# Input streaming for the embedding lookup: variable-size x loads into a tile-granular SBUF ring, a new pool of landing semaphores, and fewer is_set buffers

A Trainium2 kernel in raw Bass, reviewed for correctness before it was run.

## The reference

~~~python
import numpy as np
import jax
import jax.numpy as jnp
def _softmax(x, axis=-1):
    return jax.nn.softmax(x, axis=axis)
def _gelu(x):
    return jax.nn.gelu(x, approximate=True)
def _silu(x):
    return jax.nn.silu(x)
def _sigmoid(x):
    return jax.nn.sigmoid(x)
def _layernorm(x, axis=-1, eps=1e-05):
    m = jnp.mean(x, axis=axis, keepdims=True)
    v = jnp.var(x, axis=axis, keepdims=True)
    return (x - m) / jnp.sqrt(v + eps)
def _scatter_add(tgt, idx, src, axis=0):
    return tgt.at[idx].add(src)
def _segment_sum(src, seg, n):
    return jax.ops.segment_sum(src, seg, n)
kernel_name = 'mk_rec_standalone_d1_rec_r8_ec5f32'
def setup_inputs(seed: int=0):
    np.random.seed(seed)
    _w = jnp.asarray
    def _rec_inputs():
        import jax
        import jax.numpy as jnp
        _rk = jax.random.key(seed)
        r_x0 = jax.random.bernoulli(jax.random.fold_in(_rk, 1), 1e-05, (1024, 12500)).astype(jnp.float32)
        r_x1 = jax.random.bernoulli(jax.random.fold_in(_rk, 2), 2e-05, (1024, 6250)).astype(jnp.float32)
        r_x2 = jax.random.bernoulli(jax.random.fold_in(_rk, 3), 5e-05, (1024, 2500)).astype(jnp.float32)
        r_x3 = jax.random.bernoulli(jax.random.fold_in(_rk, 4), 0.0001, (1024, 1250)).astype(jnp.float32)
        r_x4 = jax.random.bernoulli(jax.random.fold_in(_rk, 5), 0.0002, (1024, 625)).astype(jnp.float32)
        r_x5 = jax.random.bernoulli(jax.random.fold_in(_rk, 6), 0.0005, (1024, 250)).astype(jnp.float32)
        r_x6 = jax.random.bernoulli(jax.random.fold_in(_rk, 7), 0.001, (1024, 1000)).astype(jnp.float32)
        r_x7 = jax.random.bernoulli(jax.random.fold_in(_rk, 8), 0.002, (1024, 500)).astype(jnp.float32)
        r_x8 = jax.random.bernoulli(jax.random.fold_in(_rk, 9), 0.005, (1024, 200)).astype(jnp.float32)
        r_x9 = jax.random.bernoulli(jax.random.fold_in(_rk, 10), 0.01, (1024, 100)).astype(jnp.float32)
        return (r_x0, r_x1, r_x2, r_x3, r_x4, r_x5, r_x6, r_x7, r_x8, r_x9)
    r_x0, r_x1, r_x2, r_x3, r_x4, r_x5, r_x6, r_x7, r_x8, r_x9 = _rec_inputs()
    def _L0_rec_setup():
        import jax, jax.numpy as jnp
        import numpy as np
        VOCABS = [12500, 6250, 2500, 1250, 625, 250, 1000, 500, 200, 100]
        BATCH = 1024
        EMB_DIM = 64
        key = jax.random.key(seed)
        inp = {}
        for i, v in enumerate(VOCABS):
            key, k_idx, k_w = jax.random.split(key, 3)
            idx = jax.random.randint(k_idx, (BATCH,), 0, v)
            inp[f'x{i}'] = jax.nn.one_hot(idx, v, dtype=jnp.float32)
            inp[f'w{i}'] = jax.random.normal(k_w, (v, EMB_DIM), dtype=jnp.float32) * 0.05
        return inp
    _L0_rec_all = _L0_rec_setup()
    _L0_rec_in = {k: v for k, v in _L0_rec_all.items() if k in ('w0', 'w1', 'w2', 'w3', 'w4', 'w5', 'w6', 'w7', 'w8', 'w9')}
    del _L0_rec_all
    return {'r_x0': r_x0, 'r_x1': r_x1, 'r_x2': r_x2, 'r_x3': r_x3, 'r_x4': r_x4, 'r_x5': r_x5, 'r_x6': r_x6, 'r_x7': r_x7, 'r_x8': r_x8, 'r_x9': r_x9, 'L0_rec_w0': _L0_rec_in['w0'], 'L0_rec_w1': _L0_rec_in['w1'], 'L0_rec_w2': _L0_rec_in['w2'], 'L0_rec_w3': _L0_rec_in['w3'], 'L0_rec_w4': _L0_rec_in['w4'], 'L0_rec_w5': _L0_rec_in['w5'], 'L0_rec_w6': _L0_rec_in['w6'], 'L0_rec_w7': _L0_rec_in['w7'], 'L0_rec_w8': _L0_rec_in['w8'], 'L0_rec_w9': _L0_rec_in['w9']}
def reference(r_x0, r_x1, r_x2, r_x3, r_x4, r_x5, r_x6, r_x7, r_x8, r_x9, L0_rec_w0, L0_rec_w1, L0_rec_w2, L0_rec_w3, L0_rec_w4, L0_rec_w5, L0_rec_w6, L0_rec_w7, L0_rec_w8, L0_rec_w9):
    import jax
    import jax.numpy as jnp
    def _L0_rec_ref(x0, x1, x2, x3, x4, x5, x6, x7, x8, x9, w0, w1, w2, w3, w4, w5, w6, w7, w8, w9):
        import jax, jax.numpy as jnp
        import numpy as np
        VOCABS = [12500, 6250, 2500, 1250, 625, 250, 1000, 500, 200, 100]
        BATCH = 1024
        EMB_DIM = 64
        xs = [x0, x1, x2, x3, x4, x5, x6, x7, x8, x9]
        ws = [w0, w1, w2, w3, w4, w5, w6, w7, w8, w9]
        embs = [jnp.dot(x, w) for x, w in zip(xs, ws)]
        emb_sum = embs[0]
        q_emb = jnp.dot(xs[0] ** 2, ws[0] ** 2)
        for i in range(1, len(xs)):
            emb_sum = emb_sum + embs[i]
            q_emb = q_emb + jnp.dot(xs[i] ** 2, ws[i] ** 2)
        fm_ans = 0.5 * (emb_sum ** 2 - q_emb)
        return jnp.concatenate([fm_ans] + embs, axis=-1)
    y = _L0_rec_ref(r_x0, r_x1, r_x2, r_x3, r_x4, r_x5, r_x6, r_x7, r_x8, r_x9, L0_rec_w0, L0_rec_w1, L0_rec_w2, L0_rec_w3, L0_rec_w4, L0_rec_w5, L0_rec_w6, L0_rec_w7, L0_rec_w8, L0_rec_w9)
    return y
_drawn_inputs = setup_inputs
def setup_inputs(seed=0):
    import zlib
    import numpy as np
    out = dict(_drawn_inputs(seed))
    spreads = {}
    factors = {}
    for name, (base, spread) in spreads.items():
        noise = np.random.default_rng([zlib.crc32(name.encode()), seed]).standard_normal(out[name].shape)
        drawn = base * np.exp(spread * noise) if base else spread * noise
        out[name] = jnp.asarray(drawn.astype(out[name].dtype))
    for name, factor in factors.items():
        out[name] = (out[name] * factor).astype(out[name].dtype)
    return out
~~~

## The kernel before

This version passed the check below.

~~~python
from contextlib import ExitStack
import concourse.bass as bass
from concourse import mybir
ALU = mybir.AluOpType
ACT = mybir.ActivationFunctionType
F32 = mybir.dt.float32
F32R = mybir.dt.float32r
U32 = mybir.dt.uint32
U8 = mybir.dt.uint8
I32 = mybir.dt.int32
P = 128
D = 64
BATCH = 1024
NB = BATCH // P
HALF = BATCH // 2
VOCABS = [12500, 6250, 2500, 1250, 625, 250, 1000, 500, 200, 100]
NT = len(VOCABS)
TILES = [-(-v // P) for v in VOCABS]
TAIL = [-(-(v - P * (tiles - 1)) // 16) * 16 for v, tiles in zip(VOCABS, TILES)]
FULL = [2, 2, 2, 2]
ORDER = [
    (8, [[1, 1]]),
    (9, [[1]]),
    (5, [[1, 1]]),
    (4, [[2, 2, 1]]),
    (7, [[2, 1, 1]]),
    (3, [[2, 2, 2], [2, 1, 1]]),
    (2, [FULL, [2, 2, 2], [2, 2, 1, 1]]),
    (1, [FULL] * 6 + [[1]]),
    (0, [FULL] * 12 + [[1, 1]]),
    (6, [[2, 2, 2, 1, 1]]),
]
LAST = ORDER[-1][0]
CHUNK = max(FULL)
GROUP = sum(FULL)
SLOTS = 8
SETS = 5
WHOLES = 3
PAIRS = 4
AHEAD = 3
COPY_AFTER, TURN_AFTER, ADD_AFTER = 2, 3, 5
PROBE = 1.0 + 2.0 ** -20
class Chunk:
    def __init__(self, k, table, tile, n, at):
        self.k, self.table, self.tile, self.n, self.at = k, table, tile, n, at
        self.slot, self.turn = k % SLOTS, k // SLOTS
        self.tail = tile + n == TILES[table]
        self.rows = TAIL[table] if TILES[table] == 1 else P
        self.group = None
class Group:
    def __init__(self, g, place, table, tile, sizes, k):
        self.g, self.place, self.table, self.tile = g, place, table, tile
        self.tiles, self.whole, self.pair = sum(sizes), g % WHOLES, g % PAIRS
        self.chunks, at = [], 0
        for n in sizes:
            self.chunks.append(Chunk(k + len(self.chunks), table, tile + at, n, at))
            at += n
        for chunk in self.chunks:
            chunk.group = self
        self.end = k + len(sizes)
        self.before = P - TAIL[table] if self.chunks[-1].tail and TILES[table] > 1 else 0
        self.loads = 1 + (self.tiles > 1) + 1 if self.before else 1
def plan():
    groups, k = [], 0
    for n, (table, lists) in enumerate(ORDER):
        tile = 0
        for sizes in lists:
            groups.append(Group(len(groups), n, table, tile, sizes, k))
            k, tile = groups[-1].end, tile + sum(sizes)
        assert tile == TILES[table] and lists[-1][-1] == 1
    return groups
GROUPS = plan()
CHUNKS = [chunk for group in GROUPS for chunk in group.chunks]
NGROUPS, NCHUNKS = len(GROUPS), len(CHUNKS)
G_ORDER = [9] + [t for t in range(NT) if t != 9]
BEGIN = [min(g.chunks[0].k for g in GROUPS if g.place == n) for n in range(NT)]
END = [max(g.end for g in GROUPS if g.place == n) for n in range(NT)]
W_LOADS = [sum(other.loads for other in GROUPS[:group.g + 1] if other.whole == group.whole)
           for group in GROUPS]
FLAG_MAX = P * NCHUNKS * CHUNK * BATCH
def due(k, after):
    return [n for n in range(NT - 1) if min(END[n] - 1 + after, NCHUNKS - 1) == k]
def rec_kernel(nc, xs, ws, out):
    x_dram = [x[0:P * (n - 1)].rearrange("(p t) b -> p (t b)", p=P) if n > 1 else None
              for n, x in zip(TILES, xs)]
    x_end = [x[max(P * (n - 2) + rows, 0):P * (n - 1) + rows] for n, rows, x in zip(TILES, TAIL, xs)]
    w_dram = [w.rearrange("(p t) d -> p (t d)", p=P) for w in ws]
    with ExitStack() as ctx:
        def sb(name, shape, dt):
            return ctx.enter_context(nc.sbuf_tensor(name, shape, dt))
        def sem(name):
            return ctx.enter_context(nc.semaphore(name))
        sums = ctx.enter_context(nc.psum_tensor("sums", [P, NB, 512], F32))
        x_ring = sb("x_ring", [P, SLOTS * CHUNK * BATCH], F32)
        is_set = [sb(f"is_set{i}", [P, CHUNK * BATCH], F32R) for i in range(SETS)]
        is_one = [sb(f"is_one{i}", [P, CHUNK * BATCH], U8) for i in range(2)]
        one_counts = sb("one_counts", [P, NCHUNKS], F32)
        set_counts = sb("set_counts", [P, NCHUNKS], F32)
        odd_counts = sb("odd_counts", [P, NCHUNKS + 1], F32)
        odd_total = sb("odd_total", [P, 1], F32)
        odd_flag = sb("odd_flag", [1, 1], I32)
        ones = sb("ones", [P, P], F32)
        identity = sb("identity", [P, P], F32)
        probe = sb("probe", [P, 1], F32)
        probe_high = sb("probe_high", [P, 1], F32R)
        whole = [sb(f"whole{i}", [P, 2, GROUP, D], F32) for i in range(WHOLES)]
        high = [sb(f"high{i}", [P, GROUP, 2 * D], F32R) for i in range(PAIRS)]
        low = [sb(f"low{i}", [P, GROUP, 2 * D], F32R) for i in range(PAIRS)]
        turned = [sb(f"turned{i}", [P, BATCH], F32) for i in range(2)]
        total = sb("total", [P, NB, 2, D], F32)
        results = sb("results", [P, NT + 1, NB, D], F32)
        g_weights = sb("g_weights", [P, 2, D], F32)
        w_landed = [sem(f"w_landed{i}") for i in range(WHOLES)]
        x_landed = [sem(f"x_landed{s}") for s in range(SLOTS)]
        x_multiplied = sem("x_multiplied")
        ones_counted = sem("ones_counted")
        set_counted = sem("set_counted")
        squared = sem("squared")
        high_ready = sem("high_ready")
        probe_ready = sem("probe_ready")
        parts_ready = sem("parts_ready")
        constants = sem("constants")
        unit_ready = sem("unit_ready")
        sums_copied = sem("sums_copied")
        sums_turned = sem("sums_turned")
        emb_copied = sem("emb_copied")
        added = sem("added")
        squared_sum = sem("squared_sum")
        fm_ready = sem("fm_ready")
        odd_compared = sem("odd_compared")
        odd_ready = sem("odd_ready")
        odd_summed = sem("odd_summed")
        flag_ready = sem("flag_ready")
        stored = sem("stored")
        gx_landed = sem("gx_landed")
        gw_landed = sem("gw_landed")
        gz_landed = sem("gz_landed")
        gx_ready = sem("gx_ready")
        g_multiplied = sem("g_multiplied")
        g_added = sem("g_added")
        g_chain = sem("g_chain")
        g_done = sem("g_done")
        block = ctx.enter_context(nc.Block())
        def in_slot(slot, elements):
            at = slot * CHUNK * BATCH
            return x_ring[:, at:at + elements]
        def x_of(chunk):
            return in_slot(chunk.slot, chunk.n * BATCH)[0:chunk.rows]
        def part_of(group, part):
            return part[group.pair][:, 0:group.tiles, :].rearrange("p t (m d) -> p m t d", m=2)
        def summing(n, half):
            return 2 * (n % 2) + half
        def turning(n):
            at = 4 + 2 * (n % 2)
            return sums[:, at:at + 2, :].rearrange("p a (b m d) -> p (a b) m d", m=2, d=D)
        halves = (slice(0, NB // 2), slice(NB // 2, NB))
        @block.sync
        def _(sp):
            for chunk in CHUNKS:
                if chunk.k >= SLOTS:
                    sp.wait_ge(ones_counted, chunk.k - SLOTS + 1)
                    sp.wait_ge(set_counted, chunk.k - SLOTS + 1)
                at = chunk.tile * BATCH
                sp.dma_start(x_of(chunk),
                             x_end[chunk.table] if chunk.tail else
                             x_dram[chunk.table][:, at:at + chunk.n * BATCH]
                             ).then_inc(x_landed[chunk.slot], 16)
            for n, (t, _) in enumerate(ORDER[:-1]):
                sp.wait_ge(emb_copied, n + 1)
                sp.dma_start(out[t + 1], results[:, t + 1, :, :]).then_inc(stored, 16)
            sp.wait_ge(fm_ready, 1)
            sp.dma_start(out[0], results[:, 0, :, :]).then_inc(stored, 16)
            sp.wait_ge(flag_ready, 1)
            odd = sp.value_load(odd_flag[0:1, 0:1], min_val=0, max_val=FLAG_MAX)
            sp.wait_ge(stored, 16 * (NT + 1))
            with sp.If(odd != 0):
                base = zeros = 0
                for t in G_ORDER:
                    end, rows = TILES[t] - 1, TAIL[t]
                    if end:
                        with sp.Fori(0, end) as i:
                            sp.wait_ge(g_multiplied, base + i + 1)
                            sp.dma_start(in_slot(0, BATCH), x_dram[t][:, bass.ds(i * BATCH, BATCH)]
                                         ).then_inc(gx_landed, 16)
                            sp.dma_start(g_weights[:, 0, :], w_dram[t][:, bass.ds(i * D, D)]
                                         ).then_inc(gw_landed, 16)
                    sp.wait_ge(g_multiplied, base + end + 1)
                    sp.dma_start(in_slot(0, BATCH)[0:x_end[t].shape[0]], x_end[t]).then_inc(gx_landed, 16)
                    w_end, before = w_dram[t][:, end * D:TILES[t] * D], P - rows if end else 0
                    if before:
                        sp.dma_start(g_weights[0:before, 0, :], w_end[rows:P]).then_inc(gz_landed, 16)
                        zeros += 1
                        sp.wait_ge(gz_landed, 16 * zeros)
                    sp.dma_start(g_weights[before:P, 0, :], w_end[0:P - before]).then_inc(gw_landed, 16)
                    base += TILES[t]
                sp.wait_ge(g_done, 1)
                for n in range(NT + 1):
                    sp.dma_start(out[n], results[:, n, :, :]).then_inc(stored, 16)
                sp.wait_ge(stored, 2 * 16 * (NT + 1))
        @block.scalar
        def _(act):
            def load_w(group):
                if group.g >= WHOLES:
                    act.wait_ge(parts_ready, group.g - WHOLES + 1)
                at, w, landed = group.tile * D, w_dram[group.table], w_landed[group.whole]
                straight = group.tiles - 1 if group.before else group.tiles
                if straight:
                    act.dma_start(whole[group.whole][:, 0, 0:straight, :], w[:, at:at + straight * D]
                                  ).then_inc(landed, 16)
                if group.before:
                    before, rows = group.before, P - group.before
                    end = whole[group.whole][:, 0, straight, :]
                    w_end = w[:, at + straight * D:at + group.tiles * D]
                    act.dma_start(end[before:P], w_end[0:rows]).then_inc(landed, 16)
                    act.dma_start(end[0:before], w_end[rows:P]).then_inc(landed, 16)
            def square(group):
                act.wait_ge(w_landed[group.whole], 16 * W_LOADS[group.g])
                w = whole[group.whole][:, :, 0:group.tiles, :]
                nc.scalar.activation(w[:, 1], w[:, 0], ACT.Square).then_inc(squared, 1)
            def count_set(chunk):
                act.wait_ge(x_landed[chunk.slot], 16 * (chunk.turn + 1))
                if chunk.k >= SETS:
                    act.wait_ge(x_multiplied, chunk.k - SETS + 1)
                nc.scalar.activation(
                    is_set[chunk.k % SETS][0:chunk.rows, 0:chunk.n * BATCH],
                    x_of(chunk).bitcast(U32), ACT.Sign,
                    accum_out=set_counts[0:chunk.rows, chunk.k:chunk.k + 1]).then_inc(set_counted, 1)
            def copy_sums(n):
                act.wait_ge(x_multiplied, END[n])
                if n >= 2:
                    act.wait_ge(sums_turned, n - 1)
                at = summing(n, 0)
                nc.scalar.activation(turned[n % 2][:, :].rearrange("p (a b) -> p a b", a=2),
                                     sums[:, at:at + 2, :], ACT.Copy).then_inc(sums_copied, 1)
            def copy_emb(n, t):
                act.wait_ge(sums_turned, n + 1)
                nc.scalar.activation(results[:, t + 1, :, :], turning(n)[:, :, 0, :], ACT.Copy
                                     ).then_inc(emb_copied, 1)
            for group in GROUPS[:AHEAD]:
                load_w(group)
            act.wait_ge(constants, 4)
            for group in GROUPS[:AHEAD - 1]:
                square(group)
            for group in GROUPS:
                for c, chunk in enumerate(group.chunks):
                    count_set(chunk)
                    if c == min(1, len(group.chunks) - 1):
                        if group.g + AHEAD < NGROUPS:
                            load_w(GROUPS[group.g + AHEAD])
                    if c == min(2, len(group.chunks) - 1) and group.g + AHEAD - 1 < NGROUPS:
                        square(GROUPS[group.g + AHEAD - 1])
                    for n in due(chunk.k, COPY_AFTER):
                        copy_sums(n)
                    for n in due(chunk.k, ADD_AFTER):
                        copy_emb(n, ORDER[n][0])
            n = NT - 1
            act.wait_ge(x_multiplied, END[n])
            act.wait_ge(sums_turned, n - 1)
            for half in range(2):
                nc.scalar.activation(turned[n % 2][:, half * HALF:(half + 1) * HALF],
                                     sums[:, summing(n, half), :], ACT.Copy).then_inc(sums_copied, 1)
            for half, blocks in enumerate(halves):
                act.wait_ge(added, n + half + 1)
                nc.scalar.activation(results[:, LAST + 1, blocks, :], turning(n)[:, blocks, 0, :],
                                     ACT.Copy).then_inc(emb_copied, 1)
            act.wait_ge(emb_copied, NT + 1)
            act.dma_start(out[LAST + 1], results[:, LAST + 1, :, :]).then_inc(stored, 16)
            act.wait_ge(odd_summed, 1)
            nc.scalar.activation(odd_flag[0:1, 0:1], sums[0:1, summing(NT - 2, 0), 0:1], ACT.Copy
                                 ).then_inc(flag_ready, 1)
        @block.gpsimd
        def _(pool):
            pool.wait_ge(constants, 4)
            nc.gpsimd.affine_select(identity[:, :], ones[:, :], [[-1, P]], ALU.is_equal, 0.0, base=0,
                                    channel_multiplier=1).then_inc(unit_ready, 1)
            nc.gpsimd.tensor_copy(probe_high[:, :], probe[:, :]).then_inc(probe_ready, 1)
            for group in GROUPS:
                g = group.g
                w, upper = whole[group.whole][:, :, 0:group.tiles, :], part_of(group, high)
                pool.wait_ge(squared, g + 1)
                if g >= PAIRS:
                    pool.wait_ge(x_multiplied, GROUPS[g - PAIRS].end)
                nc.gpsimd.tensor_copy(upper, w).then_inc(high_ready, 1)
                pool.wait_ge(high_ready, g + 1)
                nc.gpsimd.tensor_tensor(part_of(group, low), w, upper.bitcast(F32),
                                        ALU.subtract).then_inc(parts_ready, 1)
        @block.tensor
        def _(pe):
            def multiply(chunk):
                group, n = chunk.group, chunk.group.place
                pe.wait_ge(set_counted, chunk.k + 1)
                if chunk.k == BEGIN[n] and n >= 2:
                    pe.wait_ge(sums_copied, n - 1)
                x = is_set[chunk.k % SETS]
                for t in range(chunk.n):
                    for part in (low, high):
                        w = part[group.pair][0:chunk.rows, chunk.at + t, :]
                        first = chunk.k == BEGIN[n] and t == 0 and part is low
                        for half in range(2):
                            at = t * BATCH + half * HALF
                            last = nc.tensor.matmul(sums[:, summing(n, half), :], w,
                                                    x[0:chunk.rows, at:at + HALF], start=first,
                                                    stop=False, skip_group_check=True)
                last.then_inc(x_multiplied, 1)
            def turn(n, blocks):
                for b in range(blocks.start, blocks.stop):
                    last = nc.tensor.transpose(turning(n)[:, b, :, :],
                                               turned[n % 2][:, b * P:(b + 1) * P], identity[:, :])
                last.then_inc(sums_turned, 1)
            pe.wait_ge(constants, 4)
            pe.wait_ge(unit_ready, 1)
            for group in GROUPS:
                pe.wait_ge(parts_ready, group.g + 1)
                for chunk in group.chunks:
                    multiply(chunk)
                    for n in due(chunk.k, TURN_AFTER):
                        pe.wait_ge(sums_copied, n + 1)
                        if n >= 2:
                            pe.wait_ge(emb_copied, n - 1)
                            pe.wait_ge(added, n - 1)
                        turn(n, slice(0, NB))
            n = NT - 1
            pe.wait_ge(emb_copied, n - 1)
            pe.wait_ge(added, n - 1)
            for half, blocks in enumerate(halves):
                pe.wait_ge(sums_copied, n + half + 1)
                turn(n, blocks)
            pe.wait_ge(odd_ready, 1)
            nc.tensor.matmul(sums[0:1, summing(NT - 2, 0), 0:1], odd_total[:, :], ones[:, 0:1],
                             start=True, stop=True, skip_group_check=True).then_inc(odd_summed, 1)
            pe.wait_ge(flag_ready, 1)
            odd = pe.value_load(odd_flag[0:1, 0:1], min_val=0, max_val=FLAG_MAX)
            with pe.If(odd != 0):
                with pe.Fori(0, sum(TILES)) as i:
                    pe.wait_ge(gx_landed, 16 * (i + 1))
                    pe.wait_ge(gw_landed, 16 * (i + 1))
                    pe.wait_ge(gx_ready, 2 * (i + 1))
                    for b in range(NB):
                        block_b = slice(b * P, (b + 1) * P)
                        nc.tensor.matmul(sums[:, b, 0:D], in_slot(0, BATCH)[:, block_b],
                                         g_weights[:, 0, :], start=True, stop=True,
                                         skip_group_check=True)
                        last = nc.tensor.matmul(sums[:, b, D:2 * D], in_slot(1, BATCH)[:, block_b],
                                                g_weights[:, 1, :], start=False, stop=True,
                                                skip_group_check=True)
                    last.then_inc(g_multiplied, 1)
        @block.vector
        def _(dve):
            nc.vector.memset(ones[:, :], 1.0).then_inc(constants, 1)
            nc.vector.memset(probe[:, :], PROBE).then_inc(constants, 1)
            nc.vector.memset(one_counts[:, :], 0.0).then_inc(constants, 1)
            nc.vector.memset(set_counts[:, :], 0.0).then_inc(constants, 1)
            dve.wait_ge(constants, 4)
            def count_ones(chunk):
                dve.wait_ge(x_landed[chunk.slot], 16 * (chunk.turn + 1))
                if chunk.k >= 2:
                    dve.wait_ge(ones_counted, chunk.k - 1)
                nc.vector.tensor_scalar(
                    is_one[chunk.k % 2][0:chunk.rows, 0:chunk.n * BATCH], x_of(chunk), 1.0, None,
                    ALU.is_equal, ALU.add,
                    accum_out=one_counts[0:chunk.rows, chunk.k:chunk.k + 1]).then_inc(ones_counted, 1)
            def add(n):
                dve.wait_ge(emb_copied, n + 1)
                if not n:
                    nc.vector.tensor_copy(total[:, :, :, :], turning(n)).then_inc(added, 1)
                    return
                dve.wait_ge(added, n)
                nc.vector.tensor_tensor(total[:, :, :, :], turning(n), total[:, :, :, :], ALU.add
                                        ).then_inc(added, 1)
            for chunk in CHUNKS:
                count_ones(chunk)
                for n in due(chunk.k, ADD_AFTER):
                    add(n)
            dve.wait_ge(ones_counted, NCHUNKS)
            dve.wait_ge(set_counted, NCHUNKS)
            nc.vector.tensor_tensor(odd_counts[:, 0:NCHUNKS], set_counts[:, :], one_counts[:, :],
                                    ALU.subtract).then_inc(odd_compared, 1)
            dve.wait_ge(probe_ready, 1)
            nc.vector.tensor_scalar(odd_counts[:, NCHUNKS:], probe_high[:, :].bitcast(F32), 1.0, None,
                                    ALU.not_equal).then_inc(odd_compared, 1)
            dve.wait_ge(odd_compared, 2)
            nc.vector.tensor_reduce(odd_total[:, :], odd_counts[:, :], mybir.AxisListType.X,
                                    ALU.add).then_inc(odd_ready, 1)
            n = NT - 1
            emb_sum, q_total, fm = total[:, :, 0, :], total[:, :, 1, :], results[:, 0, :, :]
            dve.wait_ge(added, n)
            for half, blocks in enumerate(halves):
                dve.wait_ge(sums_turned, n + half + 1)
                nc.vector.tensor_tensor(total[:, blocks, :, :], turning(n)[:, blocks, :, :],
                                        total[:, blocks, :, :], ALU.add).then_inc(added, 1)
            dve.wait_ge(added, NT + 1)
            nc.vector.scalar_tensor_tensor(out=fm, in0=emb_sum, scalar=0.5, in1=emb_sum, op0=ALU.mult,
                                           op1=ALU.mult).then_inc(squared_sum, 1)
            dve.wait_ge(squared_sum, 1)
            nc.vector.scalar_tensor_tensor(out=fm, in0=q_total, scalar=-0.5, in1=fm,
                                           op0=ALU.mult, op1=ALU.add).then_inc(fm_ready, 1)
            dve.wait_ge(flag_ready, 1)
            odd = dve.value_load(odd_flag[0:1, 0:1], min_val=0, max_val=FLAG_MAX)
            with dve.If(odd != 0):
                steps = [0]
                def g_link(ins):
                    ins.then_inc(g_chain, 1)
                    steps[0] += 1
                    dve.wait_ge(g_chain, steps[0])
                dve.wait_ge(stored, 16 * (NT + 1))
                dve.wait_ge(x_multiplied, NCHUNKS)
                g_link(nc.vector.memset(in_slot(0, BATCH), 0.0))
                nc.vector.nop().then_inc(g_multiplied, 1)
                g_link(nc.vector.memset(total[:, :, :, :], 0.0))
                base = 0
                for t in G_ORDER:
                    emb = results[:, t + 1, :, :]
                    g_link(nc.vector.memset(emb, 0.0))
                    def add_tile(i):
                        dve.wait_ge(gx_landed, 16 * (base + i + 1))
                        dve.wait_ge(gw_landed, 16 * (base + i + 1))
                        x, w = in_slot(0, BATCH), g_weights[:, 0, :]
                        nc.vector.tensor_tensor(in_slot(1, BATCH), x, x, ALU.mult
                                                ).then_inc(gx_ready, 1)
                        nc.vector.tensor_tensor(g_weights[:, 1, :], w, w, ALU.mult).then_inc(gx_ready, 1)
                        dve.wait_ge(g_multiplied, base + i + 2)
                        nc.vector.tensor_tensor(emb, emb, sums[:, :, 0:D], ALU.add)
                        nc.vector.tensor_tensor(q_total, q_total, sums[:, :, D:2 * D], ALU.add
                                                ).then_inc(g_added, 1)
                        dve.wait_ge(g_added, base + i + 1)
                    if TILES[t] > 1:
                        with dve.Fori(0, TILES[t] - 1) as i:
                            add_tile(i)
                    add_tile(TILES[t] - 1)
                    base += TILES[t]
                    g_link(nc.vector.tensor_tensor(emb_sum, emb_sum, emb, ALU.add))
                g_link(nc.vector.tensor_tensor(fm, emb_sum, emb_sum, ALU.mult))
                g_link(nc.vector.tensor_tensor(fm, fm, q_total, ALU.subtract))
                nc.vector.tensor_scalar(fm, fm, 0.5, None, ALU.mult).then_inc(g_done, 1)
def kernel(**inputs):
    import numpy as _np
    import concourse.bacc as _bacc
    from concourse.bass_utils import run_bass_kernel_spmd as _run
    nc = _bacc.Bacc("TRN2", target_bir_lowering=False, num_devices=1)
    arrays, xs, ws = {}, [], []
    for i, (tiles, rows) in enumerate(zip(TILES, TAIL)):
        x, w = _np.asarray(inputs[f"r_x{i}"]), _np.asarray(inputs[f"L0_rec_w{i}"])
        full = P * (tiles - 1)
        x = _np.pad(x.T, ((0, full + rows - VOCABS[i]), (0, 0)))
        w = _np.pad(w, ((0, full + P - VOCABS[i]), (0, 0)))
        w = _np.concatenate([w[:full].reshape(P, tiles - 1, D), w[full:].reshape(P, 1, D)], 1)
        for name, a, aps in ((f"in_x{i}_dram", x, xs), (f"in_w{i}_dram", w.reshape(P * tiles, D), ws)):
            a = _np.ascontiguousarray(a)
            arrays[name] = a
            aps.append(nc.dram_tensor(name, a.shape, F32, kind="ExternalInput").ap())
    out = nc.dram_tensor("out_0_dram", (NT + 1, P, NB, D), F32, kind="ExternalOutput").ap()
    rec_kernel(nc, xs, ws, out)
    r = _run(nc, [arrays], core_ids=[0])
    got = r.results[0]["out_0_dram"]
    return _np.ascontiguousarray(got.transpose(2, 1, 0, 3).reshape(BATCH, (NT + 1) * D))
~~~

## The change

The change decouples the size of an x transfer from the size of a compute chunk. Consecutive chunks of a group are joined into one load of up to eight 128-row tiles, so that the DMA of a `FULL` group moves 4 MiB instead of 1 MiB per chunk, while tail tiles and the last table keep their own small loads. The loads are placed at build time in a 24-tile ring. Each load records the chunk count that must be consumed before its bytes and its landing semaphore may be used again. Three `is_set` buffers instead of five make room for the larger ring.

~~~diff
--- before.py
+++ after.py
@@ -32,22 +32,32 @@
 ]
 LAST = ORDER[-1][0]
 CHUNK = max(FULL)
 GROUP = sum(FULL)
-SLOTS = 8
-SETS = 5
+LOAD = 8
+RING = 24
+LANDS = 12
+SETS = 3
 WHOLES = 3
 PAIRS = 4
 AHEAD = 3
 COPY_AFTER, TURN_AFTER, ADD_AFTER = 2, 3, 5
 PROBE = 1.0 + 2.0 ** -20
 class Chunk:
     def __init__(self, k, table, tile, n, at):
         self.k, self.table, self.tile, self.n, self.at = k, table, tile, n, at
-        self.slot, self.turn = k % SLOTS, k // SLOTS
         self.tail = tile + n == TILES[table]
         self.rows = TAIL[table] if TILES[table] == 1 else P
-        self.group = None
+        self.group = self.load = None
+class Load:
+    def __init__(self, i, chunks, at):
+        self.chunks, self.at, self.i = chunks, at, i
+        self.table, self.tile, self.tail = chunks[0].table, chunks[0].tile, chunks[0].tail
+        self.n, self.rows = sum(chunk.n for chunk in chunks), chunks[0].rows
+        self.end = chunks[-1].k + 1
+        self.land, self.turn = i % LANDS, i // LANDS
+        for chunk in chunks:
+            chunk.load, chunk.within = self, chunk.tile - self.tile
 class Group:
     def __init__(self, g, place, table, tile, sizes, k):
         self.g, self.place, self.table, self.tile = g, place, table, tile
         self.tiles, self.whole, self.pair = sum(sizes), g % WHOLES, g % PAIRS
@@ -71,8 +81,27 @@
     return groups
 GROUPS = plan()
 CHUNKS = [chunk for group in GROUPS for chunk in group.chunks]
 NGROUPS, NCHUNKS = len(GROUPS), len(CHUNKS)
+def plan_loads():
+    lists = []
+    for group in GROUPS:
+        joined = []
+        for chunk in group.chunks:
+            if joined and (chunk.tail or group.table == LAST or sum(c.n for c in joined) + chunk.n > LOAD):
+                lists.append(joined)
+                joined = []
+            joined.append(chunk)
+        lists.append(joined)
+    loads, at = [], 0
+    for i, chunks in enumerate(lists):
+        at = 0 if at + sum(chunk.n for chunk in chunks) > RING else at
+        loads.append(Load(i, chunks, at))
+        at += loads[-1].n
+        loads[-1].free = max([o.end for o in loads[:-1] if o.at < at and loads[-1].at < o.at + o.n] +
+                             [o.end for o in loads[:-1] if o.land == loads[-1].land] + [0])
+    return loads
+LOADS = plan_loads()
 G_ORDER = [9] + [t for t in range(NT) if t != 9]
 BEGIN = [min(g.chunks[0].k for g in GROUPS if g.place == n) for n in range(NT)]
 END = [max(g.end for g in GROUPS if g.place == n) for n in range(NT)]
 W_LOADS = [sum(other.loads for other in GROUPS[:group.g + 1] if other.whole == group.whole)
@@ -90,9 +119,9 @@
             return ctx.enter_context(nc.sbuf_tensor(name, shape, dt))
         def sem(name):
             return ctx.enter_context(nc.semaphore(name))
         sums = ctx.enter_context(nc.psum_tensor("sums", [P, NB, 512], F32))
-        x_ring = sb("x_ring", [P, SLOTS * CHUNK * BATCH], F32)
+        x_ring = sb("x_ring", [P, RING * BATCH], F32)
         is_set = [sb(f"is_set{i}", [P, CHUNK * BATCH], F32R) for i in range(SETS)]
         is_one = [sb(f"is_one{i}", [P, CHUNK * BATCH], U8) for i in range(2)]
         one_counts = sb("one_counts", [P, NCHUNKS], F32)
         set_counts = sb("set_counts", [P, NCHUNKS], F32)
@@ -110,9 +139,9 @@
         total = sb("total", [P, NB, 2, D], F32)
         results = sb("results", [P, NT + 1, NB, D], F32)
         g_weights = sb("g_weights", [P, 2, D], F32)
         w_landed = [sem(f"w_landed{i}") for i in range(WHOLES)]
-        x_landed = [sem(f"x_landed{s}") for s in range(SLOTS)]
+        x_landed = [sem(f"x_landed{s}") for s in range(LANDS)]
         x_multiplied = sem("x_multiplied")
         ones_counted = sem("ones_counted")
         set_counted = sem("set_counted")
         squared = sem("squared")
@@ -140,13 +169,12 @@
         g_added = sem("g_added")
         g_chain = sem("g_chain")
         g_done = sem("g_done")
         block = ctx.enter_context(nc.Block())
-        def in_slot(slot, elements):
-            at = slot * CHUNK * BATCH
-            return x_ring[:, at:at + elements]
+        def in_ring(tile, n):
+            return x_ring[:, tile * BATCH:(tile + n) * BATCH]
         def x_of(chunk):
-            return in_slot(chunk.slot, chunk.n * BATCH)[0:chunk.rows]
+            return in_ring(chunk.load.at + chunk.within, chunk.n)[0:chunk.rows]
         def part_of(group, part):
             return part[group.pair][:, 0:group.tiles, :].rearrange("p t (m d) -> p m t d", m=2)
         def summing(n, half):
             return 2 * (n % 2) + half
@@ -155,17 +183,19 @@
             return sums[:, at:at + 2, :].rearrange("p a (b m d) -> p (a b) m d", m=2, d=D)
         halves = (slice(0, NB // 2), slice(NB // 2, NB))
         @block.sync
         def _(sp):
-            for chunk in CHUNKS:
-                if chunk.k >= SLOTS:
-                    sp.wait_ge(ones_counted, chunk.k - SLOTS + 1)
-                    sp.wait_ge(set_counted, chunk.k - SLOTS + 1)
-                at = chunk.tile * BATCH
-                sp.dma_start(x_of(chunk),
-                             x_end[chunk.table] if chunk.tail else
-                             x_dram[chunk.table][:, at:at + chunk.n * BATCH]
-                             ).then_inc(x_landed[chunk.slot], 16)
+            free = 0
+            for load in LOADS:
+                if load.free > free:
+                    free = load.free
+                    sp.wait_ge(ones_counted, free)
+                    sp.wait_ge(set_counted, free)
+                at = load.tile * BATCH
+                sp.dma_start(in_ring(load.at, load.n)[0:load.rows],
+                             x_end[load.table] if load.tail else
+                             x_dram[load.table][:, at:at + load.n * BATCH]
+                             ).then_inc(x_landed[load.land], 16)
             for n, (t, _) in enumerate(ORDER[:-1]):
                 sp.wait_ge(emb_copied, n + 1)
                 sp.dma_start(out[t + 1], results[:, t + 1, :, :]).then_inc(stored, 16)
             sp.wait_ge(fm_ready, 1)
@@ -179,14 +209,14 @@
                     end, rows = TILES[t] - 1, TAIL[t]
                     if end:
                         with sp.Fori(0, end) as i:
                             sp.wait_ge(g_multiplied, base + i + 1)
-                            sp.dma_start(in_slot(0, BATCH), x_dram[t][:, bass.ds(i * BATCH, BATCH)]
+                            sp.dma_start(in_ring(0, 1), x_dram[t][:, bass.ds(i * BATCH, BATCH)]
                                          ).then_inc(gx_landed, 16)
                             sp.dma_start(g_weights[:, 0, :], w_dram[t][:, bass.ds(i * D, D)]
                                          ).then_inc(gw_landed, 16)
                     sp.wait_ge(g_multiplied, base + end + 1)
-                    sp.dma_start(in_slot(0, BATCH)[0:x_end[t].shape[0]], x_end[t]).then_inc(gx_landed, 16)
+                    sp.dma_start(in_ring(0, 1)[0:x_end[t].shape[0]], x_end[t]).then_inc(gx_landed, 16)
                     w_end, before = w_dram[t][:, end * D:TILES[t] * D], P - rows if end else 0
                     if before:
                         sp.dma_start(g_weights[0:before, 0, :], w_end[rows:P]).then_inc(gz_landed, 16)
                         zeros += 1
@@ -217,9 +247,9 @@
                 act.wait_ge(w_landed[group.whole], 16 * W_LOADS[group.g])
                 w = whole[group.whole][:, :, 0:group.tiles, :]
                 nc.scalar.activation(w[:, 1], w[:, 0], ACT.Square).then_inc(squared, 1)
             def count_set(chunk):
-                act.wait_ge(x_landed[chunk.slot], 16 * (chunk.turn + 1))
+                act.wait_ge(x_landed[chunk.load.land], 16 * (chunk.load.turn + 1))
                 if chunk.k >= SETS:
                     act.wait_ge(x_multiplied, chunk.k - SETS + 1)
                 nc.scalar.activation(
                     is_set[chunk.k % SETS][0:chunk.rows, 0:chunk.n * BATCH],
@@ -336,12 +366,12 @@
                     pe.wait_ge(gw_landed, 16 * (i + 1))
                     pe.wait_ge(gx_ready, 2 * (i + 1))
                     for b in range(NB):
                         block_b = slice(b * P, (b + 1) * P)
-                        nc.tensor.matmul(sums[:, b, 0:D], in_slot(0, BATCH)[:, block_b],
+                        nc.tensor.matmul(sums[:, b, 0:D], in_ring(0, 1)[:, block_b],
                                          g_weights[:, 0, :], start=True, stop=True,
                                          skip_group_check=True)
-                        last = nc.tensor.matmul(sums[:, b, D:2 * D], in_slot(1, BATCH)[:, block_b],
+                        last = nc.tensor.matmul(sums[:, b, D:2 * D], in_ring(1, 1)[:, block_b],
                                                 g_weights[:, 1, :], start=False, stop=True,
                                                 skip_group_check=True)
                     last.then_inc(g_multiplied, 1)
         @block.vector
@@ -351,9 +381,9 @@
             nc.vector.memset(one_counts[:, :], 0.0).then_inc(constants, 1)
             nc.vector.memset(set_counts[:, :], 0.0).then_inc(constants, 1)
             dve.wait_ge(constants, 4)
             def count_ones(chunk):
-                dve.wait_ge(x_landed[chunk.slot], 16 * (chunk.turn + 1))
+                dve.wait_ge(x_landed[chunk.load.land], 16 * (chunk.load.turn + 1))
                 if chunk.k >= 2:
                     dve.wait_ge(ones_counted, chunk.k - 1)
                 nc.vector.tensor_scalar(
                     is_one[chunk.k % 2][0:chunk.rows, 0:chunk.n * BATCH], x_of(chunk), 1.0, None,
@@ -403,9 +433,9 @@
                     steps[0] += 1
                     dve.wait_ge(g_chain, steps[0])
                 dve.wait_ge(stored, 16 * (NT + 1))
                 dve.wait_ge(x_multiplied, NCHUNKS)
-                g_link(nc.vector.memset(in_slot(0, BATCH), 0.0))
+                g_link(nc.vector.memset(in_ring(0, 1), 0.0))
                 nc.vector.nop().then_inc(g_multiplied, 1)
                 g_link(nc.vector.memset(total[:, :, :, :], 0.0))
                 base = 0
                 for t in G_ORDER:
@@ -413,10 +443,10 @@
                     g_link(nc.vector.memset(emb, 0.0))
                     def add_tile(i):
                         dve.wait_ge(gx_landed, 16 * (base + i + 1))
                         dve.wait_ge(gw_landed, 16 * (base + i + 1))
-                        x, w = in_slot(0, BATCH), g_weights[:, 0, :]
-                        nc.vector.tensor_tensor(in_slot(1, BATCH), x, x, ALU.mult
+                        x, w = in_ring(0, 1), g_weights[:, 0, :]
+                        nc.vector.tensor_tensor(in_ring(1, 1), x, x, ALU.mult
                                                 ).then_inc(gx_ready, 1)
                         nc.vector.tensor_tensor(g_weights[:, 1, :], w, w, ALU.mult).then_inc(gx_ready, 1)
                         dve.wait_ge(g_multiplied, base + i + 2)
                         nc.vector.tensor_tensor(emb, emb, sums[:, :, 0:D], ALU.add)
~~~

## The check

The check is the build for the chip, then a run in the instruction-level simulator with its race detector on. The run must end, and the outputs must be finite and agree with the reference within bounds. The ways it can end:

A. it passes
B. a data race: two accesses to the same memory (SBUF, PSUM or DRAM) that nothing orders, a PSUM bank conflict among them
C. a semaphore race: a wait that different increments can meet, or an increment or clear that is not ordered with a wait and can change what the wait sees
D. deadlock or hang: instructions wait on each other for ever, whether the build finds the cycle, the simulator stops, or the run times out
E. NaN or inf turns up in an output or on the way
F. wrong values: finite, but they differ from the reference by more than the check allows
G. a read of memory that was never written or still holds another tile's data, or an access out of bounds
H. the build refuses the kernel: no space, an operand or instruction that the hardware rules do not allow, or a check of the builder such as low-precision accumulation
I. the chip stops the program with an error

## The review, before the run

**Space.** `x_ring` grows from 64 to 96 KiB and `is_set` shrinks from 40 to 24 KiB. The rest, in bytes:
- `is_one` 4096, `whole` 12288, `high` and `low` 32768.
- `turned` 8192, `total` 4096, `results` 22528.
- about 3 KiB of small tensors, with 108 chunks.

The total is about 209,860 bytes per partition. The Trainium skill's SBUF page leaves about 208 KiB (212,992 bytes) on trn2 after the descriptor scratch. It fits with some 3 KiB over, and a fourth `is_set` would not. This is the tightest number in the change. There are 43 named semaphores.

**Ring placement.** The plan gives 42 loads.
- Loads 0 to 11 fill tiles 0 to 24 exactly (23 + 1 is not above `RING`).
- Load 12 (8 tiles) wraps to 0. Loads 13 to 15 follow at 8, 14 and 19. Load 16 wraps again because 20 + 8 > 24.
- After the single-tile load 22 at 0, loads 23 and 24 sit at 1..9 and 9..17, and load 25 wraps to 0..8.

**Overwrite of x.** `free` is computed after `at += loads[-1].n`, so `o.at < at and loads[-1].at < o.at + o.n` is a proper interval test over all earlier loads. Load 17 (8..16) overlaps loads 13 and 14, giving free 27. Load 18 gives 28 through load 15. Load 25 gives 57 through load 23.

SP waits on both `ones_counted` and `set_counted`, the only two readers of x in the main path. Skipping a wait when `load.free <= free` is sound because the earlier wait was at least as strong. In the main path PE reads `is_set`, not the ring.

**Landing semaphores.** Loads i and i+12 share one. The `o.land` term makes the later load wait until both readers have finished every chunk of the earlier one. So `16 * (chunk.load.turn + 1)` can be met only by its own DMA. Several chunks waiting on one value is harmless.

**Addressing.** `within = chunk.tile - self.tile` matches the contiguous `(t b)` layout. Tails are always alone: `chunk.tail` splits the load, and the plan asserts that the last size is 1. So `x_end` still pairs with a one-tile destination. Table 9 keeps 112 rows on both sides. An 8-tile row is 32 KiB and 8192 elements. No use of `in_slot`, `slot` or `SLOTS` remains.

**is_set with three buffers.** `act.wait_ge(x_multiplied, chunk.k - SETS + 1)` waits for chunk k-3, the previous user of that buffer.

**Deadlock.** This is the place to work out, because of the shallower sets.
- `count_set(k)` needs PE past chunk k-3. A `BEGIN[n]` at or before k-3 needs `copy_sums(n-2)`, issued at ACT chunk `END[n-2]+1`, at most k-3, so already done.
- Tightest case: PE chunk 3 (`BEGIN[2]`) needs `copy_sums(0)` at ACT chunk 3. That needs chunks 0 and 1 multiplied, and `count_set(3)` needs only chunk 0. Both are met.
- `copy_emb(n)` at chunk `END[n]+4` needs the turn after PE chunk `END[n]+2`, whose set is counted. That turn needs `add(n-2)` at DVE chunk `END[n-2]+4`, at most `END[n]+2`, already landed.
- Every `free` names chunks from earlier loads, so SP never waits for its own load.

**Other shared state.** PSUM banks, `turned`, `whole`, `high`, `low` and the result stores keep their waits. Place 8's add is due at chunk 107, the last one, as before.

**Fallback branch.** `in_ring(0, 1)` and `in_ring(1, 1)` are adjacent and disjoint. DVE passes `set_counted`, `ones_counted` and `x_multiplied` before the memset. The 0/1 inputs leave the flag zero.

**Numerics.** Matmul order and operands are unchanged.

Least trusted: the SBUF total, then `free` in `plan_loads`.

A 88%, B 3%, C 2%, D 2%, E 0.5%, F 1%, G 0.5%, H 3%, I 0%

Forecast: A

## The result

The version passed the check. It also gave the right result on a Trainium2 chip.

## Why

The version passed the check and gave the right result on a Trainium2 chip. The lines below explain why; the counterfactual slips were not run.

**Bytes of x used again.** Joining chunks gives 42 loads in a 24-tile ring. In the main path SP writes the ring; only `count_ones` on DVE and `count_set` on ACT read it, because PE reads `is_set`. The reuse test is `o.at < at and loads[-1].at < o.at + o.n`, evaluated after `at += loads[-1].n`, so `at` is the end of the new load.
- Load 12 covers tiles 0 to 7 and waits for 7 chunks. Load 17 waits for 27 and load 25 for 57.
- SP waits on both `ones_counted` and `set_counted` with that number. The skip when `load.free` is not larger is sound, because an equal or stronger wait already stands earlier on SP.
- Had the test run before `at` advanced, load 12 would overlap nothing. Only its landing term, 1 chunk, would remain, and it could overwrite tiles that chunks 1 to 6 still need. Not run.

**Landing semaphores.** Loads i and i+12 share one. Two DMAs in flight on one semaphore can satisfy a wait early, as the Trainium skill's page "DMA: Bandwidth & Descriptors" states. Here the second is never issued while the first is unread. The `o.land` term guarantees this, though in this plan the overlap term is larger for each of loads 12 to 41: 7 against 1 for load 12, 97 against 81 for load 41. So `16 * (chunk.load.turn + 1)` has one meaning.

**Tails.** `x_dram` holds only the tiles before the last, and `load.tail` comes from `chunks[0].tail`. A tail joined behind other chunks would be looked for in `x_dram`, which does not hold it. `chunk.tail or` in `plan_loads` always splits it off.

**Three is_set buffers.** `act.wait_ge(x_multiplied, chunk.k - SETS + 1)` orders ACT's write of chunk k after PE's reads of chunk k-3.

The shallower depth also tightens the loop between ACT and PE. On PE, `pe.wait_ge(sums_copied, n - 1)` stands before the matmuls of chunk 3. On ACT, `copy_sums(0)` stands after `count_set` of chunk 3, which needs only chunk 0 multiplied; the copy itself needs chunks 0 and 1. Both come before the waiting chunk, so it resolves.

If `COPY_AFTER` were 5, `copy_sums(0)` would stand after `count_set` of chunk 6. With three buffers that count waits for chunk 3, and chunk 3 waits for that copy: a cycle. With five buffers the same count waits only for chunk 1. Not run.

**Space.** The ring grows by 32 KiB and `is_set` shrinks by 16 KiB. The declared shapes total 209,700 bytes per partition before any padding, against about 208 KiB usable in the skill's page "SBUF — State Buffer". A fourth `is_set` needs 8 KiB and would exceed that figure. The build accepted the kernel.

**Values.** Matmul operands and their order are untouched, and `within` indexes the same contiguous `(t b)` columns as before.

**Not settled.** No output shows which side of `If(odd != 0)` ran. Both sides aim at the same result, so a right answer does not prove which path was taken, and the edited `in_ring` lines of the fallback may not have been exercised. No timing is shown either, so any gain from larger loads is open.

## On a chip

A simulator pass leaves open whether real DMA completion times and engine overlap keep to the order the waits describe; the reported chip run is evidence on that for the path that ran on its inputs. The `x_landed` semaphores are one place where a chip could differ, for the reason given under Why, and the code shows no two x loads in flight on one of them. Which branch of `If(odd != 0)` the chip took is not shown.

## The review in hindsight

The forecast was right. The deciding step was placing loads around several wraps of the ring with real numbers and reading `free` as "a proper interval test over all earlier loads", then tracing the tightest wait, PE chunk 3 against `copy_sums(0)`, for the smaller `SETS`. The byte count answered the space part of the build risk.

There is one real gap. The review says "The 0/1 inputs leave the flag zero", but `odd_counts` has one more column: `probe_high[:, :].bitcast(F32), 1.0, None, ALU.not_equal`. The flag is zero only if the F32R copy also rounds `PROBE` to 1.0. That was assumed rather than worked out. It does not change the verdict: the run passed, and the fallback is written to recompute and store the same outputs after the main-path results.

The review also credits the `o.land` term with the wait between loads that share a semaphore. That is true as a guarantee, but the overlap term is larger for every load from 12 on in this plan, and loads 0 to 11 have neither term.

## What to carry to other kernels

When a fixed slot ring becomes a variable-size ring, place every load with numbers and check that the overlap test uses the new load's end and covers all earlier loads and all readers. Treat the bytes and the completion semaphore as two separate things being reused, because DMAs in flight together on one semaphore can satisfy each other's waits. When a buffer count is cut to pay for the ring, redo the wait loops between the engines as well as the byte total.
